# A change to a kernel

A Trainium2 kernel in raw Bass. Each change is traced through the code before it is run; then its result is given, and at the end why.

## The inputs

From the reference program:

~~~python
kernel_name = 'mk_seq_preln_d2_jaxref_r8_3b0ab9'
~~~

The reference program's inputs, by name, type and shape:

~~~text
L0_attn_x: float32 [8, 256, 256]
L0_attn_w_qkv: float32 [256, 768]
L0_attn_w_out: float32 [256, 256]
L0_attn_q_gamma: float32 [16]
L0_attn_k_gamma: float32 [16]
L0_ffn_router_w: float32 [16, 256]
L0_ffn_router_bias: float32 [16]
L0_ffn_Wu: float32 [16, 256, 128]
L0_ffn_Wg: float32 [16, 256, 128]
L0_ffn_Wd: float32 [16, 128, 256]
L0_ffn_Su: float32 [1, 256, 256]
L0_ffn_Sg: float32 [1, 256, 256]
L0_ffn_Sd: float32 [1, 256, 256]
L1_attn_w_q: float32 [256, 256]
L1_attn_w_kv: float32 [32, 256]
L1_attn_w_proj: float32 [256, 256]
L1_attn_b_proj: float32 [256]
L1_ffn_router_w: float32 [256, 32]
L1_ffn_router_bias: float32 [32]
L1_ffn_w_gate: float32 [32, 256, 128]
L1_ffn_w_up: float32 [32, 256, 128]
L1_ffn_w_down: float32 [32, 128, 256]
L1_ffn_sw_gate: float32 [256, 256]
L1_ffn_sw_up: float32 [256, 256]
L1_ffn_sw_down: float32 [256, 256]
~~~

## The kernel

This version passes the check below. Parts that the changes do not touch are left out, as marked.

~~~python
from contextlib import ExitStack, contextmanager
import math
import concourse.bass as bass
from concourse import mybir
F32 = mybir.dt.float32
F32R = mybir.dt.float32r
I32 = mybir.dt.int32
ALU = mybir.AluOpType
ACT = mybir.ActivationFunctionType
AX_X = mybir.AxisListType.X
P = 128
H = 256
FC = H // P
B, N = 8, 256
T = B * N
NT = T // P
TB = N // P
NH, HD = 16, 16
PAIRS = NH // 2
STK = 4 * HD
QUADS = PAIRS // 2
TRI = N + P
HV = 32
HALF_HEADS = NH // 2
# ... lines 25 to 32 left out
WCOLS = 2 * FC * P + H
BIG = 3.0e38
GROUPS, TOP_GROUPS, ROUTED_SCALE = 8, 4, 2.5
NPB = 4
EXPERTS = (16, 32)
TOPK = (2, 8)
PAD = 16
REGION = P + T
NOWHERE = 1 << 20
# ... lines 42 to 48 stand in the diff
    return T * TOPK[layer] // P + EXPERTS[layer] - 1
def ds(start, size):
    return bass.DynSlice(start, size)
def numbers(nc, engine, tab, first, end, b, top):
    if b % QUAD:
        return []
# ... lines 55 to 84 left out
def stage(nc, name):
    with semaphores(nc) as make, ExitStack() as ctx:
        psum = ctx.enter_context(nc.psum_tensor(name + "psum", [P, 8, 512], F32))
        yield make, psum, ctx.enter_context(nc.Block())
def passed(eng, sem):
    eng.sem_inc(sem, 1)
def split_passes(hi_a, lo_a, hi_b, lo_b):
    return ((hi_a, hi_b), (hi_a, lo_b), (lo_a, hi_b))
def prepare(nc, env, x_tiles, weights, rope, tri_dram):
# ... lines 94 to 97 left out
    with semaphores(nc) as make_sem, ExitStack() as ctx:
        mask = ctx.enter_context(nc.sbuf_tensor("setup_mask", [P, P], F32))
        head = ctx.enter_context(nc.sbuf_tensor("setup_head", [P, 2, NH], F32))
# ... lines 101 to 105 left out
        raws = [ctx.enter_context(nc.sbuf_tensor(f"raw{i}", w[1], F32)) for i, w in enumerate(weights)]
        loaded = [make_sem(f"weights_loaded{i}") for i in range(len(weights))]
        first_loaded = make_sem("first_loaded")
        rope_loaded = make_sem("rope_loaded")
        gamma_loaded = make_sem("gamma_loaded")
        tri_loaded = make_sem("tri_loaded")
        zeroed = make_sem("zeroed")
        hi_done = make_sem("weights_hi_done")
        lo_done = make_sem("weights_lo_done")
        made = make_sem("made")
        rounded = make_sem("rounded")
        tables_done = make_sem("tables_done")
        block = ctx.enter_context(nc.Block())
        @block.sync
        def _(sp):
            sp.dma_start(env["x"][:, 0:TB], x_tiles[:, 0:TB]).then_inc(first_loaded, 16)
            sp.dma_start(cs[:, 0], rope_c.rearrange("(t p) d -> p t d", p=P)).then_inc(rope_loaded, 16)
            sp.dma_start(cs[:, 1], rope_s.rearrange("(t p) d -> p t d", p=P)).then_inc(rope_loaded, 16)
            sp.dma_start(tri[:], tri_dram).then_inc(tri_loaded, 16)
            sp.dma_start(env["x"][:, TB:NT], x_tiles[:, TB:NT]).then_inc(env["x_loaded"], 16)
            sp.wait_ge(first_loaded, 16)
        @block.gpsimd
        def _(pool):
# ... lines 129 to 139 left out
            nc.gpsimd.affine_select(out=head[:], in_=head[:], compare_op=ALU.is_ge, fill=0.0, base=0,
                                    pattern=[[-STK, 2], [-2, NH]], channel_multiplier=1).then_inc(made, 1)
            pool.wait_ge(made, 2)
            nc.gpsimd.affine_select(out=head[:], in_=head[:], compare_op=ALU.is_ge, fill=0.0, base=1,
                                    pattern=[[STK, 2], [2, NH]], channel_multiplier=-1).then_inc(made, 1)
# ... lines 145 to 148 left out
        def _(act):
            for (dram, *_), raw, sem in zip(weights, raws, loaded):
                act.dma_start(raw[:], dram).then_inc(sem, 16)
            for (_, _, hi, _), raw, sem in zip(weights, raws, loaded):
# ... lines 153 to 155 left out
        def _(dve):
# ... lines 157 to 163 left out
            nc.vector.tensor_tensor(sel_head[:], head[:, 0].unsqueeze(2).to_broadcast([P, NH, P]),
                                    head[:, 1].unsqueeze(2).to_broadcast([P, NH, P]), ALU.add).then_inc(rounded, 1)
            for i, ((_, _, hi, lo), raw, sem) in enumerate(zip(weights, raws, loaded)):
# ... lines 167 to 184 left out
def attention(nc, env, layer, wts, shared_stage, front=None, ahead_of_moe=None):
# ... lines 186 to 190 left out
    multi = layer == 0
    NK = NH if multi else 1
    QK = (NH + NK) * HD
    VW = NK * HD
    groups = [(0, 4, False), (4, 4, False)] + ([(8, 4, True), (12, 4, True)] if multi else [(8, 1, True)])
    NG = len(groups)
    NF = TB * NG
    NQ, NV = 3, 4
    group_order = [0, 2, 4, 6, 1, 3, 5, 7] if multi else [0, 2, 3, 5, 1, 4]
    group_slots = ([], [], [0], [1], [2, 3], [4, 5], [6], [7]) if multi else ([], [], [0], [1], [2, 3], [4], [5], [])
    copy_slots = ([7], [], [], [0], [1], [2, 3], [4, 5], [6]) if multi else ([], [], [], [0], [1], [2, 3], [4], [5])
    rounds = range(-3, B + 3 if front is None else B + 4)
    def live(s):
        return 0 <= s < B
# ... lines 205 to 210 left out
    if ahead_of_moe is not None:
        moe_stats_at = {(B, 0): [0], (B, 1): [1], (B, 2): [2], (B, 4): [3], (B, 5): [4], (B, 6): [5], (B + 1, 0): [6],
                        (B + 2, 0): [7]}
        moe_rstd_at = {(B, 3): (0, 3), (B, 7): (3, 6), (B + 1, 0): (6, 7), (B + 2, 0): (7, 8)}
        moe_apply_at = {(B, 7): [0, 1], (B + 1, 0): [2], (B + 1, 1): [3], (B + 1, 2): [4], (B + 1, 3): [5],
                        (B + 1, 4): [6], (B + 2, 1): [7]}
        moe_pe = {(B + 1, 0): ["x0"], (B + 1, 1): ["x1", "l0"], (B + 1, 2): ["x2", "l1"], (B + 1, 4): ["l2", "x3"],
                  (B + 1, 6): ["x4", "l3"], (B + 1, 7): ["x5", "l4", "x6", "l5"], (B + 2, 0): ["l6"],
                  (B + 2, 2): ["x7"], (B + 2, 3): ["l7"]}
# ... lines 220 to 222 left out
    turns = [(name, i + lag) for i in rounds for name, lag in (
        [("maxT", -1)] + front_turn("chT", -4) + [("yT", 2)] + moe_turns(i, 0, 2) + front_turn("ranks", -4) + [("half1", -2)] + group_turns(0, 3)
# ... lines 225 to 227 left out
    place = {turn: n for n, turn in enumerate(turns)}
# ... lines 229 to 231 left out
    if front is not None:
        unit_pe = {(B + 1, 0): [("up", 0)], (B + 1, 2): [("up", 1)], (B + 1, 3): [("down", 0)], (B + 1, 5): [("down", 1)],
                   (B + 1, 7): [("up", 2)], (B + 2, 1): [("up", 3)], (B + 2, 2): [("down", 2)], (B + 2, 6): [("down", 3)]}
        unit_act = {(B + 1, 1): 0, (B + 1, 3): 1, (B + 2, 0): 2, (B + 2, 2): 3}
        unit_dve = {(B + 1, 1): [("keep", 0)], (B + 1, 3): [("keep", 1)], (B + 1, 4): [("add", 0)], (B + 1, 6): [("add", 1)],
                    (B + 2, 0): [("keep", 2)], (B + 2, 2): [("keep", 3)], (B + 2, 3): [("add", 2)], (B + 2, 7): [("add", 3)]}
        front["units_begun"] = 4
    exp_scale = HD ** -0.5 if multi else 1.0
    pre = f"a{layer}_"
    make_sem, psum, block = shared_stage
    with ExitStack() as ctx:
        def sb(name, shape, dt=F32):
            return ctx.enter_context(nc.sbuf_tensor(pre + name, shape, dt))
        def sem(name):
            return make_sem(pre + name)
# ... lines 247 to 254 left out
        else:
            m_rows, m_xT, m_logits = ahead_of_moe["rows"], ahead_of_moe["xT"], ahead_of_moe["logits"]
            held_rows, held_xT = m_rows[:].rearrange("p t n -> p (t n)"), m_xT[:].rearrange("p c n -> p (c n)")
            homes = {"qk_raw": (held_rows, 0), "rot_c": (held_rows, TB * QK), "rot_s": (held_rows, 2 * TB * QK),
                     "masked": (held_rows, 3 * TB * QK), "rotated": (held_xT, 0),
                     "sq": (held_xT, TB * QK), "y": (held_xT, 2 * TB * QK), "v0": (held_xT, 2 * TB * QK + TB * H)}
        def wide(name, shape):
            if name not in homes:
                return sb(name, shape)
# ... lines 264 to 290 stand in the diff
        o = sb("o", [P, TB, NH, HD])
        oT_hi = sb("oT_hi", [P, FC, N], F32R)
        oT_lo = sb("oT_lo", [P, FC, N], F32R)
        if ahead_of_moe is not None:
            m_stats = sb("m_stats", [P, NT, 6])
            m_mv = sb("m_mv", [P, NT, 2])
            m_var_eps = sb("m_var_eps", [P, NT])
            m_rstd = sb("m_rstd", [P, NT])
        if front is not None:
# ... lines 300 to 322 left out
            eligible = sb("eligible", [P, TB, E])
            replaced = sb("replaced", [P, TB, E])
            total = sb("total", [P, TB])
            chosen_r = sb("chosen_r", [P, TB, E], F32R)
            chosen_both = sb("chosen_both", [P, E])
            chT = sb("chT", [E, TB, P], F32R)
# ... lines 329 to 334 stand in the diff
        t_out = [sem(f"t_out{i}") for i in range(2)]
        y_ready = sem("y_ready")
        yT_ps = sem("yT_ps")
        yT_hi_done = sem("yT_hi_done")
        qk_ps = sem("qk_ps")
        v_ps = sem("v_ps")
# ... lines 341 to 352 left out
        max_done = sem("max_done")
        max_stacked = sem("max_stacked")
        maxT_ps = sem("maxT_ps")
        st_ps = sem("st_ps")
# ... lines 357 to 405 left out
        def table(tab, t, lo=0, hi=HD):
            return tab[:, t, :, lo:hi].unsqueeze(2).to_broadcast([P, 2, NH, hi - lo])
        def all_heads(ap, t):
            return ap[:, t, :].rearrange("p (h d) -> p h d", d=HD)
        def copy_group(copy, s, i):
# ... lines 411 to 413 left out
            cols = slice(t * P, (t + 1) * P)
            if is_key:
                at = first - PAIRS
                last = copy(kT[s % NQ][:, at:at + count, cols], src)
            else:
                last = copy(qT[s % NQ][:, first:first + count, cols], src)
            last.then_inc(t_out[bank(gs[i], s)], 1)
        def q_stack(t):
            return stack[:, t, 0:NH * STK].rearrange("p (h r d) -> p h r d", r=4, d=HD)
        def k_stack(t):
            if multi:
                return stack[:, t, NH * STK:].rearrange("p (h r s d) -> p h r s d", r=2, s=2, d=HD)
            return stack[:, t, NH * STK:].rearrange("p (c r s d) -> p c r s d", c=2, r=2, s=2, d=HD)
        def q_part(ap, t):
            return ap[:, t, 0:NH * HD].rearrange("p (h d) -> p h d", d=HD).unsqueeze(2).to_broadcast([P, NH, 2, HD])
        def k_part(ap, t):
            c = ap[:, t, NH * HD:QK]
            if multi:
                return c.rearrange("p (h d) -> p h d", d=HD).unsqueeze(2).to_broadcast([P, NH, 2, HD])
            return c.unsqueeze(1).unsqueeze(1).to_broadcast([P, 2, 2, HD])
        @block.tensor
        def _(pe):
            def proj_transpose(s):
                pe.wait_ge(y_ready, s + 1)
                turn_free(pe, "yT", s)
                for c in range(FC):
                    for t in range(TB):
                        last = nc.tensor.transpose(t_bank("yT", s)[:, c * N + t * P:c * N + (t + 1) * P],
                                                   y[:, t, c * P:(c + 1) * P], ident[:])
                last.then_inc(yT_ps, 1)
            def project(out, t, lo, hi, first):
                n = 0
                for c in range(FC):
                    for a, w in split_passes(yT_hi, yT_lo, wqkv_hi, wqkv_lo):
                        last = nc.tensor.matmul(out, a[:, c, t * P:(t + 1) * P], w[:, c, lo:hi],
                                                start=first and n == 0, stop=n == 3 * FC - 1,
# ... lines 450 to 452 left out
            def proj_qk(s, t):
                if t == 0:
                    turn_done(pe, "yT", s)
                    wait(pe, v_done if multi else raw_done, s if multi else TB * s)
# ... lines 457 to 459 left out
                cols = QK if multi else QK + VW
                project(ps_p[:, 0:cols], t, 0, cols, True).then_inc(qk_ps, 1)
            def proj_v(s):
                if not multi:
# ... lines 464 to 466 left out
                for t in range(TB):
                    last = project(ps_p[:, t * VW:(t + 1) * VW], t, QK, QK + VW, t == 0)
                last.then_inc(v_ps, 1)
            def proj_group(s, n):
                i = group_order[n]
                t, g = divmod(i, NG)
                first, count, _ = groups[g]
# ... lines 474 to 476 left out
                for k in range(count):
                    last = nc.tensor.transpose(t_bank(gs[i], s)[:, k * P:(k + 1) * P].bitcast(F32R),
                                               stack[:, t, (first + k) * P:(first + k + 1) * P], ident_r[:])
                last.then_inc(group_ps, 1)
            def half_rows(hh):
                return slice(hh * STK, (hh + 1) * STK)
            def keys(s, j, hh):
                return kT[s % NQ][half_rows(hh), j if multi else 0]
            def queries(s, j, hh):
                return qT[s % NQ][half_rows(hh), j]
            def scores(s, j):
                if j in (0, PAIRS // 2):
                    for i in group_order[0:4 if j == 0 else NF]:
                        turn_done(pe, gs[i], s)
                wait(pe, max_done, PAIRS * s + j)
                banks = [ring[:, hh] for hh in range(2)]
                for hh, out in enumerate(banks):
                    nc.tensor.matmul(out[:, 0:P], queries(s, j, hh)[:, 0:P], keys(s, j, hh)[:, 0:P],
                                     start=True, stop=False, skip_group_check=True)
                for hh, out in enumerate(banks):
                    last = nc.tensor.matmul(out[:, P:TRI], queries(s, j, hh)[:, P:N], keys(s, j, hh)[:, 0:N],
                                            start=False, stop=True, skip_group_check=True)
                last.then_inc(s_ps, 1)
            def transpose_maxima(s):
                pe.wait_ge(max_stacked, s + 1)
                turn_free(pe, "maxT", s)
                for i, t in enumerate((0, 1, 1)):
                    last = nc.tensor.transpose(t_bank("maxT", s)[:, i * P:(i + 1) * P].bitcast(F32R),
                                               max_stack[:, t].rearrange("p c h s -> p (c h s)"), ident_r[:])
                last.then_inc(maxT_ps, 1)
            def shifted_scores(s, j):
                if j == 0:
                    turn_done(pe, "maxT", s)
                wait(pe, exp_done, PAIRS * s + j)
                banks = [ring[:, 2 + hh] for hh in range(2)]
                for hh, out in enumerate(banks):
                    nc.tensor.matmul(out[:, 0:N], keys(s, j, hh)[:, 0:P], queries(s, j, hh)[:, 0:N],
                                     start=True, stop=False, skip_group_check=True)
                for hh, out in enumerate(banks):
                    nc.tensor.matmul(out[:, N:TRI], keys(s, j, hh)[:, P:N], queries(s, j, hh)[:, P:N],
                                     start=False, stop=False, skip_group_check=True)
                for hh, out in enumerate(banks):
                    last = nc.tensor.matmul(out[:, 0:TRI], sel_head[half_rows(hh), 2 * j + hh],
                                            maxT[half_rows(hh), 0:TRI], start=False, stop=True,
                                            skip_group_check=True)
                last.then_inc(st_ps, 1)
            def attend(s, i):
                pe.wait_ge(cut_done, PAIRS * s + 2 * i + 2)
                if i == 0 and multi:
# ... lines 526 to 530 left out
                col = N * (i % 2)
                quad = [(HV * n, 4 * i + n if multi else 0, probs[:, (2 * i + n // 2) % NPB, n % 2])
                        for n in range(4)]
                for row, vh, pr in quad:
                    nc.tensor.matmul(ps_av[row:row + HV, col:col + N], v[s % NV][:, 0, vh], pr[:, 0:N],
                                     start=col == 0, stop=False, skip_group_check=True)
                for row, vh, pr in quad:
                    last = nc.tensor.matmul(ps_av[row:row + HV, col + P:col + N], v[s % NV][:, 1, vh], pr[:, N:TRI],
# ... lines 539 to 549 left out
            def out_transpose(s):
# ... lines 551 to 553 left out
                for c in range(FC):
# ... lines 555 to 559 left out
            def out_project(s):
                turn_done(pe, "oT", s)
                pe.wait_ge(raw_done, TB * min(B, s + 5))
                if multi:
                    pe.wait_ge(v_done, min(B, s + 4))
# ... lines 565 to 640 left out
            for i in rounds:
                for j in range(PAIRS):
# ... lines 643 to 686 left out
                    for name, u in unit_pe.get((i, j), []):
                        if u == 0 and name == "up":
                            pe.wait_ge(shared_loaded, 16)
                            pe.wait_ge(exp_done, PAIRS * B)
                            pe.wait_ge(max_done, PAIRS * B)
                        front["units"][name](pe, u)
        @block.scalar
        def _(act):
# ... lines 695 to 702 left out
            def keep_qk(s, t):
                act.wait_ge(qk_ps, TB * s + t + 1)
                wait(act, rot_done, TB * (s - 1) + t + 1)
                if multi:
                    wait(act, ss_done, TB * (s - 1) + t + 1)
                    nc.scalar.activation(sq[:, t], ps_p[:, 0:QK], ACT.Square).then_inc(sq_done, 1)
# ... lines 709 to 711 left out
                nc.scalar.activation(qk_raw[:, t], ps_p[:, 0:QK], ACT.Copy).then_inc(raw_done, 1)
# ... lines 713 to 720 left out
            def stack_his(s, t):
                act.wait_ge(scaled if multi else rot_done, TB * s + t + 1)
# ... lines 723 to 731 left out
            def maxima(s):
                act.wait_ge(maxT_ps, s + 1)
                wait(act, st_ps, PAIRS * s)
                nc.scalar.activation(maxT[:], t_bank("maxT", s)[:, 0:TRI],
                                     ACT.Copy).then_inc(t_out[bank("maxT", s)], 1)
            def exponentials(s, j):
                act.wait_ge(st_ps, PAIRS * s + j + 1)
# ... lines 739 to 839 left out
        def _(dve):
            def ln_stats(s):
# ... lines 842 to 849 left out
                passed(dve, waited_dve)
# ... lines 851 to 915 left out
            def maxima(s, j):
                dve.wait_ge(s_ps, PAIRS * s + j + 1)
                wait(dve, max_done, PAIRS * s + j - 1)
# ... lines 919 to 925 left out
                last.then_inc(max_done, 1)
            def stack_maxima(s):
                dve_max.start(s)
                dve.wait_ge(max_done, PAIRS * (s + 1))
                wait(dve, maxT_ps, s)
                both = neg_max[:].unsqueeze(2).to_broadcast([P, TB, 2, NH])
                dve_max.inc(nc.vector.tensor_copy(max_stack[:, :, :, 0:NH, 0], both))
                dve_max.wait(dve)
                nc.vector.tensor_tensor(max_stack[:, :, :, 0:NH, 1], both, max_stack[:, :, :, 0:NH, 0].bitcast(F32),
                                        ALU.subtract).then_inc(max_stacked, 1)
                dve_max.end()
            def norm_half(s, half):
# ... lines 938 to 942 left out
                hs = slice(half * HALF_HEADS, (half + 1) * HALF_HEADS)
# ... lines 944 to 963 left out
            def front_stats(m):
# ... lines 965 to 971 left out
                passed(dve, waited_dve)
# ... lines 973 to 975 left out
            def route_groups(m):
                turn_done(dve, "logits", m)
                step(nc.vector.tensor_scalar(scores_sb[:], f_exp[:], 1.0, None, ALU.add))
                passed(dve, f_scored)
# ... lines 980 to 1073 left out
            nc.vector.memset(ahead[:, P:N], 0.0)
            for at in (0, N):
                nc.vector.tensor_copy(ahead[:, at:at + P], mask_r[:].bitcast(F32))
            nc.vector.memset(zero[:], 0.0).then_inc(constants, 1)
            dve.wait_ge(constants, 1 if front is None else 3)
            nc.vector.tensor_copy(max_stack[:].rearrange("p t c h s -> p (t c h s)"),
# ... lines 1080 to 1085 left out
            for i in rounds:
                for j in range(PAIRS):
# ... lines 1088 to 1135 left out
            dve.wait_ge(out_added, B)
        @block.sync
        def _(sp):
            if layer == 0:
                for dst, src in env["plain"]:
                    sp.dma_start(dst, src).then_inc(env["late_loaded"], 16)
                for n, E in enumerate(EXPERTS):
                    sp.dma_start(env["tables"][n].rearrange("(e r) n -> r e n", e=E)[0:P],
                                 env["empty"][:, 0:row_width(n)].unsqueeze(1).to_broadcast([P, E, row_width(n)])
                                 ).then_inc(env["late_loaded"], 16)
# ... lines 1146 to 1153 stand in the diff
            def ln_rstd(s):
                pool_ln.start(s)
                pool.wait_ge(var_ready, s + 1)
                wait(pool, y_ready, s)
                passed(pool, waited_pool)
                pool_ln.inc(nc.gpsimd.tensor_scalar(var_eps[:], mv[:, :, 1], LN_EPS, None, ALU.add))
# ... lines 1160 to 1168 left out
            def front_rstd(m):
# ... lines 1170 to 1172 left out
                passed(pool, waited_pool)
# ... lines 1174 to 1191 left out
            def turn_cos(s, t):
                pool.wait_ge(raw_done, TB * s + t + 1)
                if multi:
                    wait(pool, scaled, TB * (s - 1) + t + 1)
                passed(pool, waited_pool)
                if multi:
                    pool_rot.inc(nc.gpsimd.tensor_tensor(head_view(rot_c, t), head_view(qk_raw, t), table(tab_c, t),
                                                         ALU.mult))
                else:
                    pool_rot.inc(nc.gpsimd.tensor_tensor(rot_c[:, t], qk_raw[:, t], tab_c[:, t], ALU.mult))
            def turn_sin(s, t):
                half = HD // 2
                for a, b in ((0, half), (half, 0)):
                    if multi:
                        last = nc.gpsimd.tensor_tensor(head_view(rot_s, t)[:, :, :, a:a + half],
                                                       head_view(qk_raw, t)[:, :, :, b:b + half],
                                                       table(tab_s, t, a, a + half), ALU.mult)
                    else:
                        last = nc.gpsimd.tensor_tensor(all_heads(rot_s, t)[:, :, a:a + half],
                                                       all_heads(qk_raw, t)[:, :, b:b + half],
                                                       all_heads(tab_s, t)[:, :, a:a + half], ALU.mult)
                pool_rot.inc(last)
            def turn_sum(s, t):
                if not multi:
                    wait(pool, stack_lo, TB * (s - 1) + t + 1)
                pool_rot.wait(pool)
                nc.gpsimd.tensor_tensor((rot_c if multi else rotated)[:, t], rot_c[:, t], rot_s[:, t],
                                        ALU.add).then_inc(rot_done, 1)
            def moe_rstd(first, end):
                tiles = slice(TB * first, TB * end)
# ... lines 1222 to 1228 left out
            def cut(s, j):
                pool.wait_ge(exp_done, PAIRS * s + j + 1)
                passed(pool, waited_pool)
# ... lines 1232 to 1237 left out
            scattered = 0
            for i in rounds:
                for j in range(PAIRS):
# ... lines 1241 to 1254 left out
                            turn_sin(i + 2, 1)
                        if j == 7:
                            turn_sum(i + 2, 1)
                            pool_rot.end()
                    if live(i - 1):
                        cut(i - 1, j)
# ... lines 1261 to 1271 stand in the diff
def shared_units(nc, env, make_sem, psum, ctx, ws, xT):
    x = env["x"]
    U1, U2, D = 0, P, 4 * P
    act_out = [ctx.enter_context(nc.sbuf_tensor(f"u_act_out{i}", [P, BLK], F32)) for i in range(2)]
    hid = [ctx.enter_context(nc.sbuf_tensor(f"u_hid{i}", [P, BLK], F32)) for i in range(2)]
    a_ps, b_ps, act_done, hid_done, down_ps, added = (
        make_sem("u_" + name) for name in ("a_ps", "b_ps", "act_done", "hid_done", "down_ps", "added"))
# ... lines 1279 to 1281 left out
    def up(pe, u):
        blk, half = divmod(u, 2)
        p, tokens = u % 2, slice(blk * BLK, (blk + 1) * BLK)
        wait(pe, added, u - 1)
        for at, bank, done in ((U1, 2 * p, a_ps), (U2, 2 * p + 1, b_ps)):
            for c in range(FC):
                last = nc.tensor.matmul(psum[:, bank], ws[:, half, 2 * c * P + at:2 * c * P + at + P],
                                        xT[:, c, tokens], start=c == 0, stop=c == FC - 1)
# ... lines 1290 to 1347 left out
def scatter_rows(nc, front, layer, n):
    t, k = divmod(n, TOPK[layer])
    nc.gpsimd.indirect_dma_start(
        out=front["table"][:, :],
        out_offset=bass.IndirectOffsetOnAxis(ap=front["place_at"][:, t, k:k + 1], axis=0),
        in_=front["rows"][:, t], in_offset=None).then_inc(front["scattered"][n % IN_FLIGHT], 16)
def dispatch(nc, env, layer, moe, dram, shared_stage, ctx, ready):
    x, tab, wres = env["x"], env["tab"], env["wres"]
# ... lines 1356 to 1358 left out
    rows, w_all, w_shared = dram["rows"], dram["experts"], dram["shared"]
    E, K, RW, NB = EXPERTS[layer], TOPK[layer], row_width(layer), block_count(layer)
    pre = f"d{layer}_"
# ... lines 1362 to 1365 left out
    before = const[0:E, NT + E + 2:NT + E + 2 + E]
    block_row = const[0:E, NT + 2 * E + 2:NT + 2 * E + 2 + NB]
    U1, U2, D = 0, P, 4 * P
    make_sem, psum, block = shared_stage
    def sb(name, shape, dt=F32):
        return ctx.enter_context(nc.sbuf_tensor(pre + name, shape, dt))
    def sem(name):
        return make_sem(pre + name)
# ... lines 1374 to 1396 left out
    wres_loaded = sem("wres_loaded")
# ... lines 1398 to 1409 left out
    scattered = [sem(f"scattered{i}") for i in range(2)]
# ... lines 1411 to 1417 left out
    front = {"wres_loaded": wres_loaded, "wres_count": 64, "tab_done": tab_done, "scattered": scattered}
    @block.sync
    def _(sp):
        sp.dma_start(ws[:], w_shared.rearrange("h p n -> p h n")).then_inc(shared_loaded, 16)
        for q in range(4):
            part = slice(q * E // 4, (q + 1) * E // 4)
            sp.dma_start(wres[:, part], w_all[part].rearrange("e p n -> p e n")).then_inc(wres_loaded, 16)
    @block.gpsimd
    def _(pool):
        pool.wait_ge(rows_done, 1)
        pool.wait_ge(placed, 1)
        for t in range(NT):
            for k in range(K):
                n = t * K + k
                wait(pool, scattered[n % 2], 16 * (n // 2))
                nc.gpsimd.indirect_dma_start(
                    out=rows[:, :], out_offset=bass.IndirectOffsetOnAxis(ap=place_at[:, t, k:k + 1], axis=0),
                    in_=X[:, t], in_offset=None).then_inc(scattered[n % 2], 16)
    @block.tensor
    def _(pe):
        def up(i):
            half, blk = divmod(i, NBLK)
            p, tokens = i % 2, slice(blk * BLK, (blk + 1) * BLK)
# ... lines 1441 to 1443 left out
            for at, ps, done in ((U1, ps_a[p], a_ps), (U2, ps_b[p], b_ps)):
                for c in range(FC):
                    last = nc.tensor.matmul(ps[:], ws[:, half, 2 * c * P + at:2 * c * P + at + P],
                                            xT[:, c, tokens], start=c == 0, stop=c == FC - 1)
# ... lines 1448 to 1488 left out
    def _(act):
# ... lines 1490 to 1496 left out
    def _(dve):
# ... lines 1498 to 1557 left out
def finish(nc, env, layer, moe, dram, shared_stage, front):
    x, ident, tab, wres = env["x"], env["ident"], env["tab"], env["wres"]
    ones_r = env["ones_r"]
    const, cum = moe["const"], front["cum"]
    w_all = dram["experts"]
    E, K, NB = EXPERTS[layer], TOPK[layer], block_count(layer)
    pre = f"d{layer}_"
    expert_col = const[0:E, NT + E:NT + E + 1]
    region_col = const[0:E, NT + E + 1:NT + E + 2]
    before = const[0:E, NT + E + 2:NT + E + 2 + E]
    block_row = const[0:E, NT + 2 * E + 2:NT + 2 * E + 2 + NB]
    make_sem, psum, block = shared_stage
    placed, wres_loaded, units, begun = front["placed"], front["wres_loaded"], front["units"], front["units_begun"]
    with ExitStack() as ctx:
        def sb(name, shape, dt=F32):
            return ctx.enter_context(nc.sbuf_tensor(pre + name, shape, dt))
        def sem(name):
            return make_sem(pre + name)
# ... lines 1576 to 1589 left out
        first_ps = sem("first_ps")
        lists_done = sem("lists_done")
        tab_ps = sem("tab_ps")
        tab_done = sem("tab_done")
        chain = Chain(sem("chain"), 1000)
        front["tab_done"] = tab_done
# ... lines 1596 to 1610 stand in the diff
                pe.wait_ge(placed, B)
                nc.tensor.matmul(ps_l[0:E, 0:2], cum[:], ones_r[:, 0:2], start=True, stop=True,
                                 skip_group_check=True).then_inc(count_ps, 1)
            def first():
                pe.wait_ge(blocks_done, 1)
                nc.tensor.matmul(ps_l[0:E, 8:9], before, blocks[:], start=True, stop=True,
# ... lines 1617 to 1632 left out
        def _(act):
# ... lines 1634 to 1636 left out
        def _(dve):
# ... lines 1638 to 1665 left out
def expert_blocks(nc, env, layer, dram, shared_stage, begun, out=None, front=None):
    x, ident, tab, wres = env["x"], env["ident"], env["tab"], env["wres"]
    rows, parts = dram["rows"], dram["parts"]
    E, K, RW, NB = EXPERTS[layer], TOPK[layer], row_width(layer), block_count(layer)
    NX, NY, NC = 11, 4, 3 if front is None else 4
    D = 4 * P
    pre = f"e{layer}_"
    make_sem, psum, block = shared_stage
    with ExitStack() as ctx:
        def sb(name, shape, dt=F32):
            return ctx.enter_context(nc.sbuf_tensor(pre + name, shape, dt))
        def sem(name):
            return make_sem(pre + name)
# ... lines 1679 to 1709 left out
        def _(sp):
            at = []
            sp.wait_ge(begun["tab_done"], 1)
            for landed in begun["scattered"]:
                sp.wait_ge(landed, 16 * K * NT // len(begun["scattered"]))
            for b in range(NB):
                at += numbers(nc, mybir.EngineType.SP, tab, NB, NB, b, E * REGION - P)
                wait(sp, x_ps, b - NX + 1)
                wait(sp, y_done, b - NX + 1)
                sp.dma_start(xg[b % NX][:], rows[ds(at.pop(0), P)]).then_inc(x_loaded[b % NX], 16)
            for i in range(NY):
                sp.wait_ge(stored[i], 16 * len(range(i, NB, NY)))
            for t in range(NT):
                wait(sp, summed, t - NC + 1)
                sp.dma_start(yk[t % NC][:, 0:K * H], parts[t * P * K:(t + 1) * P * K].rearrange("(p k) n -> p (k n)", k=K)
                             ).then_inc(yk_loaded[t % NC], 16)
        @block.tensor
        def _(pe):
            def turn(b):
                loaded(pe, b)
                wait(pe, xT_done, b - 1)
                for c in range(FC):
# ... lines 1732 to 1734 left out
            def up(b, e):
                pe.wait_ge(xT_done, b + 1)
                wait(pe, hid_done, b - 1)
                for c in range(FC):
                    last = nc.tensor.matmul(ps_u[b % 2][:, 0:2 * P], xT[b % 2][:, c * P:(c + 1) * P],
                                            wres[:, ds(e, 1), 2 * c * P:2 * (c + 1) * P].rearrange("p a n -> p (a n)"),
                                            start=c == 0, stop=c == FC - 1)
# ... lines 1742 to 1746 left out
            def down(b, e):
                pe.wait_ge(hT_done, b + 1)
                wait(pe, y_done, b - 1)
                nc.tensor.matmul(ps_y[b % 2][:, 0:H], hT[b % 2][:],
                                 wres[:, ds(e, 1), D:D + H].rearrange("p a n -> p (a n)"),
# ... lines 1752 to 1756 left out
            pe.wait_ge(begun["wres_loaded"], begun["wres_count"])
# ... lines 1758 to 1770 left out
        def _(act):
# ... lines 1772 to 1792 left out
            if out is not None:
                result = out.rearrange("b (t p) n -> p (b t) n", p=P)
                for q in range(4):
                    tiles = slice(q * NT // 4, (q + 1) * NT // 4)
# ... lines 1797 to 1800 left out
        def _(dve):
# ... lines 1802 to 1823 left out
            for t in range(NT):
                part = yk[t % NC]
                dve.wait_ge(yk_loaded[t % NC], 16 * (t // NC + 1))
                n = K * H // 2
                while n >= H:
                    sums.inc(nc.vector.tensor_tensor(part[:, 0:n], part[:, 0:n], part[:, n:2 * n], ALU.add))
                    sums.wait(dve)
                    n //= 2
                nc.vector.tensor_tensor(x[:, t], part[:, 0:H], x[:, t], ALU.add).then_inc(summed, 1)
            dve.wait_ge(summed, NT)
        @block.gpsimd
        def _(pool):
# ... lines 1836 to 1843 left out
def layers(nc, a, out):
    with ExitStack() as ctx:
        def sb(name, shape, dt=F32, to=ctx):
            return to.enter_context(nc.sbuf_tensor(name, shape, dt))
        env = {
            "x": sb("x", [P, NT, H]), "ident": sb("ident", [P, P]), "half_neg": sb("half_neg", [P, 1]),
            "tri_r": sb("tri_r", [P, P], F32R), "ones_r": sb("ones_r", [P, P], F32R),
            "tab": sb("tab", [1, 2 * max(block_count(layer) for layer in range(2))], I32),
        }
        dram = [{
            "rows": nc.dram_tensor(f"rows{layer}", (E * REGION, row_width(layer)), F32).ap(),
            "parts": nc.dram_tensor(f"parts{layer}", (T * TOPK[layer], H), F32).ap(),
            "experts": a[f"experts{layer}"], "shared": a[f"shared{layer}"],
        } for layer, E in enumerate(EXPERTS)]
        plain = []
        moe = []
        for layer, E in enumerate(EXPERTS):
            cols = a[f"moe_const{layer}"].shape[1]
            m = {"router": sb(f"router{layer}", [P, FC, E]), "router_bias": sb(f"router_bias{layer}_sb", [P, E]),
# ... lines 1863 to 1867 left out
        env["x_loaded"] = ctx.enter_context(nc.semaphore("x_loaded"))
        env["late_loaded"] = ctx.enter_context(nc.semaphore("late_loaded"))
# ... lines 1870 to 1872 left out
        env["sel_head"] = sb("sel_head", [P, NH, P], F32R, attn1)
        wts, weights = [{}, {}], []
        wts[1]["bias"] = sb("bias", [P, H], F32, attn1)
        for layer, to in ((1, attn1), (0, attn0)):
            if layer == 0:
                shared = {"rows": sb("m_rows", [P, NT, row_width(0)], F32, moe0), "xT": sb("m_xT", [P, FC, T], F32, moe0),
# ... lines 1879 to 1884 left out
            for name, cols in (("qkv", 3 * H if layer == 0 else H + 2 * HD), ("out", H)):
                hi, lo = (sb(f"{name}{layer}_{part}", [P, FC, cols], F32R, to) for part in ("hi", "lo"))
                w[name + "_hi"], w[name + "_lo"] = hi, lo
                weights.insert(0 if name == "qkv" and layer == 0 else 1 if layer == 0 else len(weights),
                               (a[f"{name}{layer}"].rearrange("(c p) n -> p c n", p=P), [P, FC, cols], hi, lo))
# ... lines 1890 to 1900 left out
        with nc.sbuf_tensor("wres0", [P, EXPERTS[0], WCOLS], F32) as wres:
            env["wres"] = wres
# ... lines 1903 to 1907 left out
        with ExitStack() as late:
            front = {"rows": sb("f_rows", [P, NT, row_width(1)], F32, late), "xT": sb("f_xT", [P, FC, T], F32, late),
                     "place_at": sb("f_place_at", [P, NT, 8], I32, late), "cum": sb("f_cum", [P, E], F32R, late),
                     "router": moe[1]["router"], "router_bias": moe[1]["router_bias"], "const": moe[1]["const"],
                     "table": dram[1]["rows"],
                     "scattered": [late.enter_context(nc.semaphore(f"scattered{i}")) for i in range(IN_FLIGHT)],
                     "ws": sb("f_ws", [P, 2, WCOLS], F32, late), "w_shared": dram[1]["shared"]}
            env["wres"] = nc.alloc_sbuf_tensor_at("wres1", [P, E, WCOLS], F32,
                                                  offset=nc.sbuf_usable_end // 32 * 32 - 4 * E * WCOLS)
# ... lines 1917 to 1923 stand in the diff
                    finish(nc, env, 1, moe[1], dram[1], joined, front)
                expert_blocks(nc, env, 1, dram[1], joined, front, out, front)
        attn1.close()
def position_tables():
    import numpy as np
    f = np.float32
    inv = (f(1.0) / f(10000.0) ** (np.arange(0, HD, 2, dtype=f) / f(HD))).astype(f)
    pos = np.arange(N, dtype=f)
# ... lines 1932 to 1936 left out
    power = ((pos - N // 2) / f(64)).astype(f)
    scale = (base[None, :] ** power[:, None]).astype(f)
    scale = np.concatenate([scale, scale], -1)
    both = np.stack([scale, (f(1.0) / scale).astype(f)], 1) * f(HD ** -0.5)
    xpos = [(a[:, None] * both).astype(f) for a in (cos, sin)]
    xpos = [np.concatenate([np.tile(a[:, 0], (1, NH)), a[:, 1]], -1) for a in xpos]
    return {"rope_cos": cos, "rope_sin": sin, "xpos_cos": xpos[0], "xpos_sin": xpos[1]}
def expert_layout(first, second, down):
    import numpy as np
    e = first.shape[0]
    up = np.stack([w.reshape(e, FC, P, P).transpose(0, 2, 1, 3) for w in (first, second)], 3)
    return np.ascontiguousarray(np.concatenate([up.reshape(e, P, 2 * FC * P), down], -1))
def shared_layout(first, second, down):
    import numpy as np
    def halves(w):
        return np.stack([w[:, :P], w[:, P:]])
    return expert_layout(halves(first), halves(second), down.reshape(2, P, H))
def place_constants(layer):
    import numpy as np
    E, K, NB = EXPERTS[layer], TOPK[layer], block_count(layer)
# ... lines 1957 to 1964 left out
def kernel(L0_attn_x, L0_attn_w_qkv, L0_attn_w_out, L0_attn_q_gamma, L0_attn_k_gamma, L0_ffn_router_w,
# ... lines 1966 to 1991 left out
    out = nc.dram_tensor("out_0", (B, N, H), mb.dt.float32, kind="ExternalOutput").ap()
# ... lines 1993 to 1995 left out
~~~

## The check

Each version is built for the chip and then run in the instruction-level simulator with its race detector on. The run must end, and the outputs must be finite and agree with the reference within bounds. A version can fail by a data race, a semaphore race, a deadlock, NaN or inf, wrong values, a read of memory that it has not written, or a refusal by the build. The simulator fills memory that was never written with NaN and refuses most reads of bytes that still belong to an earlier tile. The race detector takes semaphore waits and drains, with what follows from them, as order. Queue order serves between TensorE's matmuls and transposes, except in the row-tile case below; on another engine it does not order a compute instruction's write after an earlier compute instruction's read, whatever the distance. It also counts as data races, when nothing orders them, two engines on one PSUM bank and 32-partition quadrant, reads included; two matmuls from different row tiles of one tiling mode into one bank and quadrant; and two Pool instructions in which different Q7 cores both read or both write the same 16 partitions, the cores being counted from each operand's start partition. A wait on an engine's compute instruction covers its earlier compute instructions. Most reads of SBUF or PSUM bytes last written under another tensor's name are refused, padding included.

## Change 1, to the kernel above

~~~diff
--- before.py
+++ after.py
@@ -42,7 +42,8 @@
 QUAD = 4
 IN_FLIGHT = 4
 NU = 2 * NBLK
-LATE_EXPERTS = 26
+FREE_EXPERTS, LAST_EXPERTS = 26, 5
+PACED = 78
 def row_width(layer):
     return H + 2 * EXPERTS[layer]
 def block_count(layer):
@@ -264,27 +265,9 @@
             home, at = homes[name]
             flat, names = home[:, at:at + math.prod(shape[1:])], "abc"[:len(shape) - 1]
             return flat.rearrange(f"p ({' '.join(names)}) -> p {' '.join(names)}", **dict(zip(names, shape[1:])))
-        yT_hi = sb("yT_hi", [P, FC, N], F32R)
-        y = wide("y", [P, TB, H])
-        yT_lo = sb("yT_lo", [P, FC, N], F32R)
-        if multi:
-            sq = wide("sq", [P, TB, QK])
-            ss, ss_eps, rs, rs_step = (sb(name, [P, TB, NH + NK]) for name in ("ss", "ss_eps", "rs", "rs_step"))
-        qk_raw = wide("qk_raw", [P, TB, QK])
-        rot_c = wide("rot_c", [P, TB, QK])
-        rot_s = wide("rot_s", [P, TB, QK])
-        rotated = wide("rotated", [P, TB, QK])
-        pieces = NH // 2 + (NK // 2 if multi else 1)
-        stack = sb("stack", [P, TB, pieces * P], F32R)
-        qT = [sb(f"qT{i}", [P, PAIRS, N], F32R) for i in range(NQ)]
-        kT = [sb(f"kT{i}", [P, PAIRS if multi else 1, N], F32R) for i in range(NQ)]
         zero = sb("zero", [P, 1])
         v = [wide(f"v{i}", [P, TB, NK, HV]) for i in range(NV)]
-        ahead = sb("ahead", [P, TRI])
-        masked = wide("masked", [P, 2, 2, TRI])
         neg_max = sb("neg_max", [P, TB, NH])
-        max_stack = sb("max_stack", [P, TB, 2, 2 * NH, 2], F32R)
-        maxT = sb("maxT", [P, TRI], F32R)
         probs = sb("probs", [P, NPB, 2, TRI])
         av_sb = [sb(f"av_sb{i}", [P, 2, N]) for i in range(2)]
         recip = sb("recip", [P, 2, TB, HALF_HEADS])
@@ -329,6 +312,24 @@
             base_r = sb("base_r", [P, TB, E], F32R)
             places = sb("place", [P, TB, E])
             place_top = sb("place_top", [P, TB, 8])
+        yT_hi = sb("yT_hi", [P, FC, N], F32R)
+        y = wide("y", [P, TB, H])
+        yT_lo = sb("yT_lo", [P, FC, N], F32R)
+        if multi:
+            sq = wide("sq", [P, TB, QK])
+            ss, ss_eps, rs, rs_step = (sb(name, [P, TB, NH + NK]) for name in ("ss", "ss_eps", "rs", "rs_step"))
+        qk_raw = wide("qk_raw", [P, TB, QK])
+        rot_c = wide("rot_c", [P, TB, QK])
+        rot_s = wide("rot_s", [P, TB, QK])
+        rotated = wide("rotated", [P, TB, QK])
+        pieces = NH // 2 + (NK // 2 if multi else 1)
+        stack = sb("stack", [P, TB, pieces * P], F32R)
+        qT = [sb(f"qT{i}", [P, PAIRS, N], F32R) for i in range(NQ)]
+        kT = [sb(f"kT{i}", [P, PAIRS if multi else 1, N], F32R) for i in range(NQ)]
+        ahead = sb("ahead", [P, TRI])
+        masked = wide("masked", [P, 2, 2, TRI])
+        max_stack = sb("max_stack", [P, TB, 2, 2 * NH, 2], F32R)
+        maxT = sb("maxT", [P, TRI], F32R)
         m_E = EXPERTS[0]
         ring, ps_av, ps_p = psum[:, 0:4], psum[:, 4], psum[:, 5]
         ps_t = [psum[:, 6 + i] for i in range(2)]
@@ -1146,8 +1147,13 @@
             sp.wait_ge(env["late_loaded"], 16 * env["late_count"])
             if front is not None:
                 sp.dma_start(front["ws"][:], front["w_shared"].rearrange("h p n -> p h n")).then_inc(shared_loaded, 16)
-                sp.dma_start(env["wres"][:, LATE_EXPERTS:], front["w_experts"][LATE_EXPERTS:].rearrange("e p n -> p e n")
+                sp.dma_start(env["wres"][:, FREE_EXPERTS:], front["w_experts"][FREE_EXPERTS:].rearrange("e p n -> p e n")
                              ).then_inc(front["wres_loaded"], 16)
+                sp.wait_ge(st_ps, PAIRS * B)
+                sp.wait_ge(max_done, PAIRS * B)
+                for n, e in enumerate(range(FREE_EXPERTS - 1, LAST_EXPERTS - 1, -1)):
+                    sp.wait_ge(front["paced"], n + 1)
+                    sp.dma_start(env["wres"][:, e], front["w_experts"][e]).then_inc(front["wres_loaded"], 16)
                 front["placed"] = f_placed
         @block.gpsimd
         def _(pool):
@@ -1261,11 +1267,13 @@
                     if (i, j) in moe_rstd_at:
                         moe_rstd(*moe_rstd_at[i, j])
                     if front is not None and (i, j) >= (4, 3):
-                        for _ in range(2 if i <= B else 1):
+                        for _ in range(2):
                             m = scattered // (TB * TOPK[layer])
                             if scattered % (TB * TOPK[layer]) == 0:
                                 pool.wait_ge(f_placed, m + 1)
                             scatter_rows(nc, front, layer, scattered)
+                            if scattered >= PACED and scattered % 2:
+                                passed(pool, front["paced"])
                             scattered += 1
             if front is not None:
                 front["scattered_count"] = scattered
@@ -1596,15 +1604,16 @@
         @block.sync
         def _(sp):
             sp.wait_ge(placed, B)
-            for q in range(2):
-                part = slice(q * LATE_EXPERTS // 2, (q + 1) * LATE_EXPERTS // 2)
-                sp.dma_start(wres[:, part], w_all[part].rearrange("e p n -> p e n")).then_inc(wres_loaded, 16)
+            sp.dma_start(wres[:, 0:LAST_EXPERTS], w_all[0:LAST_EXPERTS].rearrange("e p n -> p e n")
+                         ).then_inc(wres_loaded, 16)
         @block.gpsimd
         def _(pool):
             for n in range(front["scattered_count"], K * NT):
                 pool.wait_ge(placed, n // (TB * K) + 1)
                 wait(pool, front["scattered"][n % IN_FLIGHT], 16 * (n // IN_FLIGHT))
                 scatter_rows(nc, front, layer, n)
+                if n % 2:
+                    passed(pool, front["paced"])
         @block.tensor
         def _(pe):
             def count():
@@ -1917,7 +1926,8 @@
             front["w_experts"] = dram[1]["experts"]
             with stage(nc, "s2_") as joined:
                 make_sem, psum, _ = joined
-                front["wres_loaded"], front["wres_count"] = make_sem("wres_loaded"), 16 * 3
+                front["paced"] = make_sem("paced")
+                front["wres_loaded"], front["wres_count"] = make_sem("wres_loaded"), 16 * (2 + FREE_EXPERTS - LAST_EXPERTS)
                 with ExitStack() as held:
                     front["units"] = shared_units(nc, env, make_sem, psum, held, front["ws"], front["xT"])
                     attention(nc, env, 1, wts[1], joined, front)
~~~

### Trace

1. Hunks in order.
- Constants: LATE_EXPERTS becomes FREE_EXPERTS=26, LAST_EXPERTS=5, PACED=78.
- Attention allocation: yT_hi, y, yT_lo, sq/ss group, qk_raw, rot_c, rot_s, rotated, stack, qT, kT, ahead, masked, max_stack, maxT move to the end of the stack. zero, v, neg_max, probs and the rest come first.
- SP in attention: wres[:, 26:] is loaded as before. New waits follow on st_ps and max_done at PAIRS*B. Then there is one load per expert 25..5, each behind `paced`.
- Pool in attention: two scatters per slot in every round, and a `paced` increment after odd scatters from 78 on.
- finish: SP loads only experts 0..4, and Pool also increments `paced`.
- layers: the new semaphore `paced`, and wres_count 16*(2+26-5).

2. Counts on wres_loaded. The increments are one DMA for 26..31, 21 DMAs for 25..5 and one for 0..4. That is 23 DMAs, 368. The constant is 16*(2+21)=368. PE waits for the full total, so no partial fill can meet the wait. The experts 0..4, 5..25 and 26..31 tile 0..31 with no gap.

3. How many scatters does attention issue now? `rounds` is range(-3, 12) with front. From (4,3), round 4 gives 5 slots and rounds 5..11 give 56, so 61 slots and 122 scatters. The total is K*NT = 8*16 = 128, so 122 stays in range. finish does 122..127. Its wait at n=122 is scattered[2] >= 16*30; the earlier DMAs on that semaphore are 2,6,..,118, which is 30, so the wait asks for all of them. n=126 asks for 31, again all. expert_blocks waits 16*128/4 = 512 on each, and 32 DMAs reach each. There is no partial-count wait.

4. Can `paced` starve SP? Odd scatters 79,81,..,121 in attention make 22 increments, and finish adds 123,125,127, for 25. SP waits 1..21. The first (expert 25) opens at scatter 79. The 18th (n=17, expert 8) opens at scatter 113, and the last (n=20, expert 5) at 119, in slot (11,7). All come from one engine in order, so no wait can be met by a different increment. SP then goes on to finish's `sp.wait_ge(placed, B)`. No Pool wait in the printed part needs an SP load issued after these.

5. Does the faster scattering make Pool wait for a place that Pool itself must still help to make? Batch m starts at scatter 16m, slot 8m, which is (m+4, 3): m=0 at (4,3), m=4 at (8,3), m=5 at (9,3), m=7 at (11,3). Batches 0 to 4 had the same offset before the change. The front's `ranks` turn is lagged by a fixed -4 (`front_turn("ranks", -4)`), so placement of batch 7 belongs to round 11 at the same offset as batch 4 in round 8. In the old code the later batches came later than that offset, so 5..7 are the new cases. The units in rounds 9 and 10 wait on exp_done and max_done totals, on shared_loaded and on their own counts. shared_loaded's DMA is issued before the new SP waits. No cycle shows.

6. Geometry of the overlap. WCOLS = 2*2*128+256 = 768, so an expert takes 3072 bytes per partition. Experts 5..25 span 64512 bytes. The moved tail for layer 1 (QK=272) is: yT_hi, y, yT_lo 3*2048=6144; qk_raw, rot_c, rot_s, rotated 4*2176=8704; stack 2*9*128*4=9216; qT 3*8192=24576; kT 3*1024=3072; ahead 1536; masked 6144; max_stack 1024; maxT 1536. The sum is 61952, if layer 1 has no homes (those lines are left out). The total allocation is unchanged, so it still ends below expert 26, whose load was already unguarded. If it ends right at that edge, experts 5..25 reach 64512-61952 = 2560 bytes past the tail, into place_top (64 B), places, base_r and buffers next to them.

7. Are those 2560 bytes a race? They lie just above expert 5's start, since expert 5 is the lowest of the span. Experts 9..25 cover only 17*3072 = 52224 bytes, all inside the tail. Experts 8..5 wait paced >= 18 or more. Pool gave those increments only after scatter 113 and later, and Pool passed `pool.wait_ge(f_placed, m + 1)` with m=7 at scatter 112. So those four loads follow f_placed >= 8, the same condition under which finish loaded these bytes before. The routing buffers are dead by then.

8. Is each tail buffer dead at st_ps >= 64 and max_done >= 64? qT and kT are read by scores and shifted_scores on PE, and the last shifted matmul carries st_ps. maxT is read by that same matmul; ACT's write of it precedes through turn_done(maxT). max_stack is written by DVE before max_stacked and read by PE transposes earlier on the PE queue. masked and ahead serve DVE `maxima`, whose last instruction carries max_done 64. stack is read by group transposes before the scores. Copies into qT/kT are waited for by `turn_done(pe, gs[i], s)` over all NF groups at j=4.

9. Pool and ACT readers of the front half of the tail: qk_raw is read by turn_cos and turn_sin, then turn_sum gives rot_done, waited by stack_his; the stack writers precede the PE transposes. yT_hi/yT_lo and y end in PE projections. All of these are upstream of st_ps 64. cut's body and the out_* bodies are partly left out. cut works behind exp_done, and the printed part shows no moved name in it. out_project uses oT, which was not moved to the tail.

10. Buffers still live late: probs, v, av_sb, recip, o, oT now sit below. Do they fall in experts 5..25? By step 6 at most 2560 bytes below the tail are covered, and lines 300 to 334 put the front's buffers there. Experts 0..4 may cover further ones, but that load stays behind placed >= B, after the out additions that batch 7's routing depends on.

11. finish's own buffers now start over zero, v, neg_max and probs rather than over yT_hi and y. finish's Pool and PE start on `placed`, and DVE comes after `dve.wait_ge(out_added, B)`. The ACT units use u_ buffers from `held`, allocated outside attention. The bodies of ACT and DVE in finish are left out, but nothing printed writes early.

12. Operands and names. `wres[:, e]` is [P, 768] and `w_experts[e]` is [P, 768], both plain SP copies, so HWDGE is legal. `front["paced"]` is made before attention runs. Layer 0 has front None, so it skips the new code; its allocation has the same sizes in a new order. The DMA section of the Trainium skill says that only the full completion increments show landing, and PE's wait is on the full 368.

13. Weighing. The riskiest new access is the load of experts 25..5 over qT, kT, stack and masked while attention still runs. It is closed by `sp.wait_ge(st_ps, PAIRS * B)` and `sp.wait_ge(max_done, PAIRS * B)`, with the low edge closed through paced and f_placed. What remains is a hidden reader of a moved buffer, or hidden homes for layer 1. The forecast is that the version passes.

Verdict before the run: it passes the check (chance of passing: 80 in 100).

### Result

The version passed the check. It also gave the right result on a Trainium2 chip.

## Why change 1 passed

A near version failed with a semaphore race:

~~~text
SemaphoreRace: SP (I-13140) waits for semaphore $102 scattered0 >= 336, which can be met by Pool (I-13480) (incremented it to 16), Pool (I-13511) (incremented it to 32), Pool (I-13536) (incremented it to 48), Pool (I-13565) (incremented it to 64), Pool (I-13586) (incremented it to 80), Pool (I-13617) (incremented it to 96), Pool (I-13642) (incremented it to 112), Pool (I-13671) (incremented it to 128), Pool (I-13692) (incremented it to 144), Pool (I-13712) (incremented it to 160), Pool (I-13732) (incremented it to 176), Pool (I-13761) (incremented it to 192), Pool (I-13782) (incremented it to 208), Pool (I-13802) (incremented it to 224), Pool (I-13822) (incremented it to 240), Pool (I-13851) [cut]
~~~

From that version to this one:

~~~diff
--- before.py
+++ after.py
@@ -44,4 +44,5 @@
 NU = 2 * NBLK
 FREE_EXPERTS, LAST_EXPERTS = 26, 5
+PACED = 78
 def row_width(layer):
     return H + 2 * EXPERTS[layer]
@@ -1151,10 +1152,7 @@
                 sp.wait_ge(st_ps, PAIRS * B)
                 sp.wait_ge(max_done, PAIRS * B)
-                ahead_of = 5 * TB * TOPK[layer]
-                for e in range(FREE_EXPERTS - 1, LAST_EXPERTS - 1, -1):
-                    sp.wait_ge(front["scattered"][ahead_of % IN_FLIGHT], 16 * (ahead_of // IN_FLIGHT + 1))
+                for n, e in enumerate(range(FREE_EXPERTS - 1, LAST_EXPERTS - 1, -1)):
+                    sp.wait_ge(front["paced"], n + 1)
                     sp.dma_start(env["wres"][:, e], front["w_experts"][e]).then_inc(front["wres_loaded"], 16)
-                    ahead_of += 2
-                front["landed"] = ahead_of
                 front["placed"] = f_placed
         @block.gpsimd
@@ -1275,4 +1273,6 @@
                                 pool.wait_ge(f_placed, m + 1)
                             scatter_rows(nc, front, layer, scattered)
+                            if scattered >= PACED and scattered % 2:
+                                passed(pool, front["paced"])
                             scattered += 1
             if front is not None:
@@ -1613,4 +1613,6 @@
                 wait(pool, front["scattered"][n % IN_FLIGHT], 16 * (n // IN_FLIGHT))
                 scatter_rows(nc, front, layer, n)
+                if n % 2:
+                    passed(pool, front["paced"])
         @block.tensor
         def _(pe):
@@ -1925,4 +1927,5 @@
             with stage(nc, "s2_") as joined:
                 make_sem, psum, _ = joined
+                front["paced"] = make_sem("paced")
                 front["wres_loaded"], front["wres_count"] = make_sem("wres_loaded"), 16 * (2 + FREE_EXPERTS - LAST_EXPERTS)
                 with ExitStack() as held:
~~~

The easiest place to break was the pacing of SP's expert loads against Pool's scatters. The near version waited on `front["scattered"][ahead_of % IN_FLIGHT]`. With `ahead_of = 5 * TB * TOPK[layer]` = 80, that is scattered0 >= 16*(20+1) = 336, the wait in the message. Twenty-one scatters (0, 4, ..., 80) reach that value if they land in order. The attention loop goes on to 84, 88 and so on, and its printed lines have no wait on `scattered` between those scatters. Increments of several DMAs can therefore make up 336, and the message lists many that could meet the wait. The rule comes from the message and from the skill's DMA page: with two DMAs in flight on one semaphore, unordered with each other, a count short of their total does not tell which landed.

Here SP waits on `front["paced"]`, which Pool alone raises with `passed(pool, front["paced"])`, by one each time and in its own order. Value n+1 has one meaning. It shows that a scatter was issued, not that it landed. That is enough, because the loads overwrite attention's buffers, not the scatters' operands. Those buffers are guarded by `sp.wait_ge(st_ps, PAIRS * B)` and `sp.wait_ge(max_done, PAIRS * B)`, and the low edge by Pool's `pool.wait_ge(f_placed, m + 1)` before scatter 112. The remaining printed waits on `scattered` ask for every increment issued so far.

The trace in hindsight. Steps 3 and 4 decided it: no partial-count wait on `scattered`, and `paced` raised by one engine in order.

A slip, in step 4: "the last (n=20, expert 5) at 119, in slot (11,7)". Round 4 has 5 slots and rounds 5 to 10 have 48, so slot 53 is (11,0). Scatter 119 is in slot 59, which is (11,6); (11,7) issues 120 and 121. Nothing depends on it.

The byte sums recount: 64512, 61952 and 2560. Steps 6, 8, 9, 10 and 11 rest partly on left-out lines: layer 1's homes, the bodies of `maxima`, `cut` and the out functions, and finish's ACT and DVE. The pass settles for the checker that no hidden reader races with the loads. The chip run gave the right result.

To carry over. When one engine is paced by another's DMAs, check whether the awaited count on their completion semaphore can be reached while later DMAs on it are in flight whose increments are ordered neither after the wait nor after the counted increments. If only progress of issue is needed, check for a separate semaphore that the issuing engine raises itself, and that other waits guard the overwritten bytes.
